# Last token group's epilogue spread over three engines, with the final output tile handled in halves, and SBUF tensors reordered

A Trainium2 kernel in raw Bass, reviewed for correctness before it was run.

## The reference

~~~python
import numpy as np
import jax
import jax.numpy as jnp
def _softmax(x, axis=-1):
    return jax.nn.softmax(x, axis=axis)
def _gelu(x):
    return jax.nn.gelu(x, approximate=True)
def _silu(x):
    return jax.nn.silu(x)
def _sigmoid(x):
    return jax.nn.sigmoid(x)
def _layernorm(x, axis=-1, eps=1e-05):
    m = jnp.mean(x, axis=axis, keepdims=True)
    v = jnp.var(x, axis=axis, keepdims=True)
    return (x - m) / jnp.sqrt(v + eps)
def _scatter_add(tgt, idx, src, axis=0):
    return tgt.at[idx].add(src)
def _segment_sum(src, seg, n):
    return jax.ops.segment_sum(src, seg, n)
kernel_name = 'mk_adaln_ffn_d1_seqx_r4_b4e9ee'
def setup_inputs(seed: int=0):
    np.random.seed(seed)
    _w = jnp.asarray
    def _rec_inputs():
        import jax
        import jax.numpy as jnp
        _rk = jax.random.key(seed)
        x = -8.015e-05 + 0.9999 * jax.random.normal(jax.random.fold_in(_rk, 1), (32, 64, 512), jnp.float32)
        _lenS = 64 - jax.random.randint(jax.random.fold_in(_rk, 7), (32,), 0, max(1, 64 // 4) + 1, jnp.int32)
        _lenS2 = 64 - jax.random.randint(jax.random.fold_in(_rk, 8), (32,), 0, max(1, 64 // 4) + 1, jnp.int32)
        cond_1024 = 0.00191187 + 0.999416 * jax.random.normal(jax.random.fold_in(_rk, 11), (32, 256), jnp.float32)
        return (x, cond_1024)
    x, cond_1024 = _rec_inputs()
    def _L0_cond_setup():
        import jax, jax.numpy as jnp
        import numpy as np
        B, N, V_DIM, Q_DIM = (64, 100, 512, 256)
        key = jax.random.key(seed)
        k1, k2, k3, k4 = jax.random.split(key, 4)
        v = jax.random.normal(k1, (B, N, V_DIM), dtype=jnp.float32)
        q = jax.random.normal(k2, (B, Q_DIM), dtype=jnp.float32)
        W3 = jax.random.normal(k3, (Q_DIM, V_DIM), dtype=jnp.float32) * (1.0 / np.sqrt(Q_DIM))
        b3 = jnp.zeros((V_DIM,), dtype=jnp.float32)
        W2 = jax.random.normal(k4, (V_DIM, V_DIM), dtype=jnp.float32) * (1.0 / np.sqrt(V_DIM))
        b2 = jnp.zeros((V_DIM,), dtype=jnp.float32)
        return {'v': v, 'q': q, 'W3': W3, 'b3': b3, 'W2': W2, 'b2': b2}
    _L0_cond_all = _L0_cond_setup()
    _L0_cond_in = {k: v for k, v in _L0_cond_all.items() if k in ('W3', 'b3', 'W2', 'b2')}
    del _L0_cond_all
    def _L0_ffn_setup():
        import jax, jax.numpy as jnp
        import numpy as np
        DIM = 512
        HIDDEN = 2048
        GROUP = 64
        def _ternary_weight(w, group_size):
            wb = w.astype(jnp.bfloat16)
            wg = wb.reshape(-1, group_size)
            scale = jnp.clip(jnp.mean(jnp.abs(wg), axis=-1, keepdims=True), 1e-08, None)
            q = jnp.clip(jnp.round(wg / scale), -1.0, 1.0)
            qs = (q * scale).reshape(w.shape).astype(w.dtype)
            return w + jax.lax.stop_gradient(qs - w)
        def _rms_norm(x):
            eps = jnp.asarray(jnp.finfo(x.dtype).eps, x.dtype)
            ms = jnp.mean(jnp.square(x), axis=-1, keepdims=True)
            return x * jax.lax.rsqrt(ms + eps)
        key = jax.random.key(seed)
        k_x, k_fc, k_proj = jax.random.split(key, 3)
        x = jax.random.normal(k_x, (4, 1024, DIM), dtype=jnp.float32)
        W_fc = jax.random.normal(k_fc, (HIDDEN, DIM), dtype=jnp.float32) / np.sqrt(DIM)
        W_proj = jax.random.normal(k_proj, (DIM, HIDDEN), dtype=jnp.float32) / np.sqrt(HIDDEN)
        return {'x': x, 'W_fc': W_fc, 'W_proj': W_proj}
    _L0_ffn_all = _L0_ffn_setup()
    _L0_ffn_in = {k: v for k, v in _L0_ffn_all.items() if k in ('W_fc', 'W_proj')}
    del _L0_ffn_all
    return {'x': x, 'cond_1024': cond_1024, 'L0_cond_W3': _L0_cond_in['W3'], 'L0_cond_b3': _L0_cond_in['b3'], 'L0_cond_W2': _L0_cond_in['W2'], 'L0_cond_b2': _L0_cond_in['b2'], 'L0_ffn_W_fc': _L0_ffn_in['W_fc'], 'L0_ffn_W_proj': _L0_ffn_in['W_proj']}
def reference(x, cond_1024, L0_cond_W3, L0_cond_b3, L0_cond_W2, L0_cond_b2, L0_ffn_W_fc, L0_ffn_W_proj):
    import jax
    import jax.numpy as jnp
    def _L0_cond_ref(v, q, W3, b3, W2, b2):
        import jax, jax.numpy as jnp
        import numpy as np
        B, N, V_DIM, Q_DIM = (64, 100, 512, 256)
        q_emb = jax.nn.relu(q @ W3 + b3)
        n = v.shape[1]
        v_sum = jnp.sum(v, axis=1, keepdims=True)
        x = (n * v + v_sum) * q_emb[:, None, :]
        return jax.nn.relu(x @ W2 + b2)
    def _L0_ffn_ref(x, W_fc, W_proj):
        import jax, jax.numpy as jnp
        import numpy as np
        DIM = 512
        HIDDEN = 2048
        GROUP = 64
        def _ternary_weight(w, group_size):
            wb = w.astype(jnp.bfloat16)
            wg = wb.reshape(-1, group_size)
            scale = jnp.clip(jnp.mean(jnp.abs(wg), axis=-1, keepdims=True), 1e-08, None)
            q = jnp.clip(jnp.round(wg / scale), -1.0, 1.0)
            qs = (q * scale).reshape(w.shape).astype(w.dtype)
            return w + jax.lax.stop_gradient(qs - w)
        def _rms_norm(x):
            eps = jnp.asarray(jnp.finfo(x.dtype).eps, x.dtype)
            ms = jnp.mean(jnp.square(x), axis=-1, keepdims=True)
            return x * jax.lax.rsqrt(ms + eps)
        w1 = _ternary_weight(W_fc, GROUP)
        h = jnp.einsum('bsd,hd->bsh', x, w1)
        h = jnp.square(jax.nn.relu(h))
        hn = _rms_norm(h)
        w2 = _ternary_weight(W_proj, GROUP)
        return jnp.einsum('bsh,dh->bsd', hn, w2)
    x = x + _L0_ffn_ref(_L0_cond_ref(x, cond_1024, L0_cond_W3, L0_cond_b3, L0_cond_W2, L0_cond_b2), L0_ffn_W_fc, L0_ffn_W_proj)
    return x
_drawn_inputs = setup_inputs
def setup_inputs(seed=0):
    import zlib
    import numpy as np
    out = dict(_drawn_inputs(seed))
    spreads = {'L0_cond_b3': (0.0, 0.1), 'L0_cond_b2': (0.0, 0.1)}
    factors = {}
    for name, (base, spread) in spreads.items():
        noise = np.random.default_rng([zlib.crc32(name.encode()), seed]).standard_normal(out[name].shape)
        drawn = base * np.exp(spread * noise) if base else spread * noise
        out[name] = jnp.asarray(drawn.astype(out[name].dtype))
    for name, factor in factors.items():
        out[name] = (out[name] * factor).astype(out[name].dtype)
    return out
~~~

## The kernel before

This version passed the check below.

~~~python
from contextlib import ExitStack
import concourse.bass as bass
from concourse import mybir
ALU = mybir.AluOpType
ACT = mybir.ActivationFunctionType
AX = mybir.AxisListType
F32 = mybir.dt.float32
F32R = mybir.dt.float32r
BF16 = mybir.dt.bfloat16
P = 128
BANK = 512
TERN_GROUP = 64
MIN_SCALE = 1e-8
RMS_EPS = 2.0 ** -23
RAW_RING = 3
READ_RING = 3
RING = 2
ACC_RING = 3
SQ_RING = 2
AHEAD = 2
QUAD = 32
WARM_UP = 5
def wait(engine, semaphore, count):
    if count > 0:
        engine.wait_ge(semaphore, count)
def adaln_ffn(
    nc: bass.Bass,
    x: bass.AP,
    cond: bass.AP,
    w_q: bass.AP,
    b_q: bass.AP,
    w_v: bass.AP,
    b_v: bass.AP,
    w_fc: bass.AP,
    w_proj: bass.AP,
    out: bass.AP,
):
    BATCHES, N, D = x.shape
    Q = cond.shape[1]
    H = w_fc.shape[0]
    GROUPS = BATCHES * N // BANK
    TT = BANK // P
    KD = D // P
    KQ = Q // P
    HJ = H // P
    GB = BANK // N
    SG = 2 * BANK // TERN_GROUP
    UNITS = GROUPS * KD
    TILES = GROUPS * HJ
    assert D == BANK and GROUPS == 4 and TT == 4 and KD == 4
    def fc_pair(a):
        return w_fc[2 * a * P:2 * (a + 1) * P, :].rearrange("(i p) d -> p i d", p=P), 2 * a
    def proj_pair(c, a):
        return (w_proj[2 * a * P:2 * (a + 1) * P, c * BANK:(c + 1) * BANK].rearrange("(i p) h -> p i h", p=P),
                HJ + KD * c + 2 * a)
    PAIRS = []
    for c in range(HJ // TT):
        PAIRS += [fc_pair(2 * c), fc_pair(2 * c + 1), proj_pair(c, 0), proj_pair(c, 1)]
    def ready_pairs(at):
        return [first for _, first in PAIRS].index(at // 2 * 2) + 1
    SUMS_AT = 2
    STEP_AT_UNIT = {0: 0, 1: 1, 3: 2, 4: 3, 5: 4, 7: 5, 8: 6, 9: 7, 11: 8, 12: 9, 13: 10, 15: 11}
    STEP_AT_TILE = {1: 12, 3: 13, 5: 14, 7: 15}
    KEEP_AT_TILE = {8: 14, 9: 15}
    x_rows = x.rearrange("b n d -> (b n) d").rearrange("(g t p) d -> g p t d", p=P, t=TT)
    out_rows = out.rearrange("b n d -> (b n) d").rearrange("(g t p) d -> g t p d", p=P, t=TT)
    with ExitStack() as ctx:
        def sb(name, shape, dt):
            return ctx.enter_context(nc.sbuf_tensor(name, shape, dt))
        def psum(name, shape, dt):
            return ctx.enter_context(nc.psum_tensor(name, shape, dt))
        def sem(name):
            return ctx.enter_context(nc.semaphore(name))
        w_t = sb("w_t", [P, 2 * HJ, BANK], F32R)
        h0_hi = sb("h0_hi", [P, KD, GROUPS * BANK], F32R)
        h0_lo = sb("h0_lo", [P, KD, GROUPS * BANK], F32R)
        x1_t = sb("x1_t", [P, RING, KD, BANK], F32)
        x_sb = sb("x_sb", [P, TT, D], F32)
        wv_sb = sb("wv_sb", [P, KD, D], F32)
        raw = sb("raw", [P, RAW_RING, 2 * BANK], F32)
        w_abs = sb("w_abs", [P, READ_RING, 2 * BANK], BF16)
        w_sign = sb("w_sign", [P, READ_RING, 2 * BANK], BF16)
        w_scale = sb("w_scale", [P, RING, 2 * BANK], BF16)
        w_tern = sb("w_tern", [P, RING, 2 * BANK], BF16)
        w_turned = sb("w_turned", [P, 2 * TT, P], BF16)
        h0_f = sb("h0_f", [P, RING, BANK], F32)
        sum_mat = sb("sum_mat", [P, P], F32)
        ident_f = sb("ident_f", [P, P], F32)
        ones = sb("ones", [P, 1], F32)
        y_hi = sb("y_hi", [P, RING, BANK], F32R)
        y_lo = sb("y_lo", [P, RING, BANK], F32R)
        q_t = sb("q_t", [P, KD, BATCHES], F32)
        bq_t = sb("bq_t", [P, KD], F32)
        bv_t = sb("bv_t", [P, KD], F32)
        abs_sum = sb("abs_sum", [P, SG], F32)
        scale = sb("scale", [P, RING, SG], BF16)
        mean_sq = sb("mean_sq", [P, TT], F32)
        root = sb("root", [P, TT], F32)
        rstd = sb("rstd", [P, TT], F32)
        wq_sb = x1_t[:, 1, 0:KQ, :]
        cond_sb = h0_f[0:BATCHES, 0, 0:Q]
        cond_t = h0_f[:, 1, 0:KQ * BATCHES].rearrange("p (k b) -> p k b", k=KQ)
        x_res = x_sb
        rstd0 = h0_f[:, 0, 0:TT]
        rsq = h0_f[:, 0, TT:2 * TT]
        half = h0_f[:, 0, 2 * TT:3 * TT]
        quad_mat = h0_f[:, 1, 0:P]
        part_sq = h0_f[:, 0, P:P + BANK // QUAD]
        o_sb = x1_t[:, 0]
        relu_y = x1_t[:, 1, 0:RING, :]
        y = x1_t[:, 1, RING:2 * RING, :]
        y_sq = wv_sb[:, 0:SQ_RING, :]
        sq_acc = wv_sb[:, SQ_RING, :]
        ps_out = psum("ps_out", [P, TT, BANK], F32)
        ps_acc = psum("ps_acc", [P, ACC_RING, BANK], F32)
        ps_x = psum("ps_x", [P, BANK], F32)
        ps_sq = ps_x[:, 0:BANK // QUAD]
        ident_ready = sem("ident_ready")
        consts_ready = sem("consts_ready")
        quad_made = sem("quad_made")
        cleared = sem("cleared")
        cond_loaded = sem("cond_loaded")
        wq_loaded = sem("wq_loaded")
        bias_loaded = sem("bias_loaded")
        wv_loaded = [sem(f"wv_loaded{i}") for i in range(KD)]
        x0_loaded = [sem(f"x0_loaded{t}") for t in range(TT)]
        x_loaded = sem("x_loaded")
        res_loaded = sem("res_loaded")
        raw_loaded = [sem(f"raw_loaded{i}") for i in range(RAW_RING)]
        condt_done = sem("condt_done")
        condt_ready = sem("condt_ready")
        q_done = sem("q_done")
        q_ready = sem("q_ready")
        xt_done = sem("xt_done")
        x1_ready = sem("x1_ready")
        h0_done = sem("h0_done")
        h0_relued = sem("h0_relued")
        h0_hi_done = sem("h0_hi_done")
        h0_split = sem("h0_split")
        abs_ready = sem("abs_ready")
        sign_ready = sem("sign_ready")
        sum_ready = sem("sum_ready")
        scale_ready = sem("scale_ready")
        spread_ready = sem("spread_ready")
        masked = sem("masked")
        picked = sem("picked")
        tern_ready = sem("tern_ready")
        turned = sem("turned")
        wt_ready = sem("wt_ready")
        hid_done = sem("hid_done")
        relued = sem("relued")
        y_ready = sem("y_ready")
        sq_ready = sem("sq_ready")
        sq_added = sem("sq_added")
        hi_done = sem("hi_done")
        split = sem("split")
        projected = sem("projected")
        tile_summed = sem("tile_summed")
        sq_summed = sem("sq_summed")
        part_summed = sem("part_summed")
        mean_ready = sem("mean_ready")
        root_ready = sem("root_ready")
        newton = sem("newton")
        rstd_ready = sem("rstd_ready")
        finished = sem("finished")
        stored = sem("stored")
        block = ctx.enter_context(nc.Block())
        def projected_at(v):
            g, j = v // HJ, v % HJ
            return (tile_summed, TT * (g + 1)) if j == HJ - 1 else (projected, (HJ - 1) * g + j + 1)
        def add_squares(engine, v):
            g, j = v // HJ, v % HJ
            engine.wait_ge(sq_ready, v + 1)
            if j == 1:
                wait(engine, part_summed, g)
                engine.tensor_tensor(sq_acc[:], y_sq[:, (v - 1) % SQ_RING, :], y_sq[:, v % SQ_RING, :], ALU.add
                                     ).then_inc(sq_added, 2)
            else:
                engine.wait_ge(sq_added, v)
                engine.tensor_tensor(sq_acc[:], sq_acc[:], y_sq[:, v % SQ_RING, :], ALU.add).then_inc(sq_added, 1)
        @block.sync
        def _(sp):
            def load_pair(i):
                wait(sp, sign_ready, i - RAW_RING + 1)
                sp.dma_start(raw[:, i % RAW_RING, :].rearrange("p (i w) -> p i w", i=2), PAIRS[i][0]
                             ).then_inc(raw_loaded[i % RAW_RING], 16)
            def turn_pair(i):
                sp.wait_ge(tern_ready, i + 1)
                wait(sp, wt_ready, i)
                sp.dma_start_transpose(out=w_turned[:], in_=w_tern[:, i % RING, :]).then_inc(turned, 16)
            def load_wv(i):
                cols = slice(i * P, (i + 1) * P)
                sp.dma_start(wv_sb[:, :, cols], w_v[:, cols].rearrange("(k p) d -> p k d", p=P)
                             ).then_inc(wv_loaded[i], 16)
            def load_x(g):
                sp.wait_ge(xt_done, KD * g)
                sp.dma_start(x_sb[:], x_rows[g]).then_inc(x_loaded, 16)
            def load_res(g):
                if g == 0:
                    sp.wait_ge(xt_done, KD * GROUPS)
                else:
                    sp.wait_ge(finished, TT * g)
                sp.dma_start(x_res[:], x_rows[g]).then_inc(res_loaded, 16)
            sp.dma_start(cond_sb, cond).then_inc(cond_loaded, 16)
            for t in range(TT):
                sp.dma_start(x_sb[:, t, :], x_rows[0, :, t, :]).then_inc(x0_loaded[t], 16)
            load_wv(0)
            load_pair(0)
            load_wv(1)
            load_pair(1)
            load_wv(2)
            load_x(1)
            load_wv(3)
            load_pair(2)
            load_pair(3)
            for i in range(len(PAIRS)):
                if i + RAW_RING + 1 < len(PAIRS):
                    load_pair(i + RAW_RING + 1)
                turn_pair(i)
                if i == 1:
                    load_x(2)
                if i == 4:
                    load_x(3)
                if i == 9:
                    load_res(0)
            for g in range(GROUPS):
                for t in range(TT):
                    sp.wait_ge(finished, TT * g + t + 1)
                    sp.dma_start(out_rows[g, t], o_sb[:, t, :]).then_inc(stored, 16)
                if g + 1 < GROUPS:
                    load_res(g + 1)
            sp.wait_ge(stored, 16 * TT * GROUPS)
        @block.tensor
        def _(pe):
            def sum_x_block(t, k):
                return pe.matmul(ps_out[:, k, t * P:(t + 1) * P], x_sb[:, t, k * P:(k + 1) * P], sum_mat[:],
                                 start=True, stop=True)
            def sum_x(g):
                pe.wait_ge(x_loaded, 16 * g)
                pe.wait_ge(x1_ready, KD * g)
                for k in range(KD):
                    for t in range(TT):
                        last = sum_x_block(t, k)
                    last.then_inc(xt_done, 1)
            def make_h0(u):
                g, m = u // KD, u % KD
                if g == 0:
                    pe.wait_ge(wv_loaded[m], 16)
                wait(pe, h0_relued, u - ACC_RING + 1)
                for k in range(KD):
                    if m == 0:
                        pe.wait_ge(x1_ready, KD * g + k + 1)
                    last = pe.matmul(ps_acc[:, u % ACC_RING, :], wv_sb[:, k, m * P:(m + 1) * P], x1_t[:, g % RING, k, :],
                                     start=(k == 0), stop=(k == KD - 1))
                last.then_inc(h0_done, 1)
            def hidden(v):
                g, j = v // HJ, v % HJ
                if v < ACC_RING:
                    pe.wait_ge(h0_relued, UNITS + v - ACC_RING + 1)
                else:
                    pe.wait_ge(relued, v - ACC_RING + 1)
                if g == 0 and j % 2 == 0:
                    pe.wait_ge(wt_ready, ready_pairs(j))
                if j == 0:
                    pe.wait_ge(h0_split, KD * (g + 1))
                for k in range(KD):
                    for part in (h0_hi, h0_lo):
                        last = pe.matmul(ps_acc[:, (UNITS + v) % ACC_RING, :], w_t[:, j, k * P:(k + 1) * P],
                                         part[:, k, g * BANK:(g + 1) * BANK],
                                         start=(k == 0 and part is h0_hi), stop=(k == KD - 1 and part is h0_lo))
                last.then_inc(hid_done, 1)
            def project_tile(v, t):
                g, j = v // HJ, v % HJ
                w = w_t[:, HJ + j, :]
                if j == 0:
                    wait(pe, finished, TT * (g - 1) + t + 1)
                for part in (y_hi, y_lo):
                    last = pe.matmul(ps_out[:, t, :], part[:, v % RING, t * P:(t + 1) * P], w,
                                     start=(j == 0 and part is y_hi), stop=(j == HJ - 1 and part is y_lo))
                if j == HJ - 1:
                    last.then_inc(tile_summed, 1)
                return last
            def project(v):
                g, j = v // HJ, v % HJ
                if g == 0 and j % TT == 0:
                    pe.wait_ge(wt_ready, ready_pairs(HJ + KD * (j // TT) + 2))
                pe.wait_ge(split, v + 1)
                for t in range(TT):
                    last = project_tile(v, t)
                if j < HJ - 1:
                    last.then_inc(projected, 1)
            def project_last_two():
                pe.wait_ge(split, TILES - 1)
                project_tile(TILES - 2, 0)
                project_tile(TILES - 2, 1)
                pe.wait_ge(split, TILES)
                project_tile(TILES - 1, 0)
                project_tile(TILES - 1, 1)
                for t in range(2, TT):
                    project_tile(TILES - 2, t)
                    project_tile(TILES - 1, t)
            def sum_squares(g):
                if g == GROUPS - 1:
                    pe.wait_ge(sq_added, HJ * (g + 1))
                    for t in range(TT):
                        last = pe.matmul(ps_sq[:, t:t + 1], sq_acc[:, t * P:(t + 1) * P], ones[:], start=True, stop=True)
                    last.then_inc(sq_summed, 1)
                    return
                pe.wait_ge(quad_made, 2 * P // QUAD)
                pe.wait_ge(part_summed, g + 1)
                pe.matmul(ps_sq, quad_mat, part_sq[:], start=True, stop=True).then_inc(sq_summed, 1)
            pe.wait_ge(ident_ready, 1)
            for i in range(WARM_UP):
                pe.matmul(ps_acc[:, 1, 0:P], ident_f[:], ident_f[:], start=True, stop=True)
            pe.wait_ge(cond_loaded, 16)
            for k in range(KQ):
                last = pe.transpose(ps_acc[:, 0, k * BATCHES:(k + 1) * BATCHES], cond_sb[:, k * P:(k + 1) * P],
                                    ident_f[0:BATCHES, 0:BATCHES])
            last.then_inc(condt_done, 1)
            for i in range(2):
                pe.matmul(ps_acc[:, 1, 0:P], ident_f[:], ident_f[:], start=True, stop=True)
            pe.wait_ge(consts_ready, 1)
            for t in range(TT):
                if t == TT // 2:
                    pe.wait_ge(condt_ready, 1)
                    pe.wait_ge(wq_loaded, 16)
                    for m in range(KD):
                        for k in range(KQ):
                            last = pe.matmul(ps_x[:, m * BATCHES:(m + 1) * BATCHES], wq_sb[:, k, m * P:(m + 1) * P],
                                             cond_t[:, k, :], start=(k == 0), stop=(k == KQ - 1))
                    last.then_inc(q_done, 1)
                pe.wait_ge(x0_loaded[t], 16)
                for k in range(KD):
                    last = sum_x_block(t, k)
                    if t == TT - 1:
                        last.then_inc(xt_done, 1)
            for u in range(UNITS):
                if u % KD == SUMS_AT and u // KD + 1 < GROUPS:
                    sum_x(u // KD + 1)
                make_h0(u)
            for v in range(AHEAD):
                hidden(v)
            for v in range(TILES - 4):
                hidden(v + AHEAD)
                if v % HJ == HJ - 1:
                    sum_squares(v // HJ)
                project(v)
            hidden(TILES - 2)
            hidden(TILES - 1)
            project(TILES - 4)
            project(TILES - 3)
            sum_squares(GROUPS - 1)
            project_last_two()
        @block.vector
        def _(dve):
            def grouped(a):
                return a.rearrange("p (s w) -> p s w", w=TERN_GROUP)
            def sum_pair(i):
                dve.wait_ge(abs_ready, i + 1)
                wait(dve, scale_ready, i)
                dve.tensor_reduce(abs_sum[:], grouped(w_abs[:, i % READ_RING, :]), AX.X, ALU.add).then_inc(sum_ready, 1)
                dve.wait_ge(sum_ready, i + 1)
                wait(dve, spread_ready, i - RING + 1)
                dve.tensor_scalar(scale[:, i % RING, :], abs_sum[:], 0.5 / TERN_GROUP, MIN_SCALE,
                                  ALU.mult, ALU.max).then_inc(scale_ready, 1)
            def ternary_pair(i):
                mask = w_abs[:, i % READ_RING, :]
                dve.wait_ge(spread_ready, i + 1)
                dve.tensor_tensor(mask, mask, w_scale[:, i % RING, :], ALU.is_gt).then_inc(masked, 1)
                dve.wait_ge(masked, i + 1)
                dve.wait_ge(sign_ready, i + 1)
                dve.tensor_tensor(mask, mask, w_sign[:, i % READ_RING, :], ALU.mult).then_inc(picked, 1)
                dve.wait_ge(picked, i + 1)
                wait(dve, turned, 16 * (i - RING + 1))
                dve.tensor_tensor(w_tern[:, i % RING, :], mask, w_scale[:, i % RING, :], ALU.mult).then_inc(tern_ready, 1)
            def step(i):
                if i + 1 < len(PAIRS):
                    sum_pair(i + 1)
                ternary_pair(i)
            def scale_x(g, k):
                dve.wait_ge(xt_done, KD * g + k + 1)
                wait(dve, h0_done, KD * (g - 1))
                x1 = x1_t[:, g % RING, k, :].rearrange("p (b n) -> p b n", n=N)
                dve.tensor_tensor(x1, ps_out[:, k, :].rearrange("p (b n) -> p b n", n=N),
                                  q_t[:, k, g * GB:(g + 1) * GB].rearrange("p (b o) -> p b o", o=1).to_broadcast([P, GB, N]),
                                  ALU.mult).then_inc(x1_ready, 1)
            def round_h0(u):
                g, m = u // KD, u % KD
                dve.wait_ge(h0_relued, u + 1)
                dve.tensor_copy(h0_hi[:, m, g * BANK:(g + 1) * BANK], h0_f[:, u % RING, :]).then_inc(h0_hi_done, 1)
            def split_y(v):
                dve.wait_ge(y_ready, v + 1)
                if v >= RING:
                    dve.wait_ge(*projected_at(v - RING))
                dve.tensor_copy(y_hi[:, v % RING, :], y[:, v % RING, :]).then_inc(hi_done, 1)
                dve.wait_ge(hi_done, v + 1)
                dve.tensor_tensor(y_lo[:, v % RING, :], y[:, v % RING, :], y_hi[:, v % RING, :], ALU.subtract).then_inc(split, 1)
            def sum_parts(g):
                dve.wait_ge(sq_added, HJ * (g + 1))
                wait(dve, sq_summed, g)
                dve.tensor_reduce(part_sq[:], sq_acc.rearrange("p (j b) -> p j b", b=QUAD), AX.X, ALU.add,
                                  apply_transpose=True).then_inc(part_summed, 1)
            def inverse_root(g):
                dve.wait_ge(sq_summed, g + 1)
                if g == GROUPS - 1:
                    dve.tensor_scalar(mean_sq[:], ps_sq[:, 0:TT], 1.0 / H, RMS_EPS, ALU.mult, ALU.add).then_inc(mean_ready, P // QUAD)
                for q in range(P // QUAD if g < GROUPS - 1 else 0):
                    rows = slice(q * QUAD, (q + 1) * QUAD)
                    dve.tensor_scalar(mean_sq[rows, :], ps_sq[rows, :].rearrange("p (t q) -> p q t", q=P // QUAD)[:, q, :],
                                      1.0 / H, RMS_EPS, ALU.mult, ALU.add).then_inc(mean_ready, 1)
                dve.wait_ge(root_ready, g + 1)
                dve.reciprocal(rstd0[:], root[:]).then_inc(newton, 1)
                dve.wait_ge(newton, 3 * g + 1)
                dve.tensor_tensor(rsq[:], rstd0[:], rstd0[:], ALU.mult).then_inc(newton, 1)
                dve.wait_ge(newton, 3 * g + 2)
                dve.scalar_tensor_tensor(out=half[:], in0=mean_sq[:], scalar=-0.5, in1=rsq[:], op0=ALU.mult,
                                         op1=ALU.mult).then_inc(newton, 1)
                dve.wait_ge(newton, 3 * g + 3)
                dve.scalar_tensor_tensor(out=rstd[:], in0=half[:], scalar=1.5, in1=rstd0[:], op0=ALU.add,
                                         op1=ALU.mult).then_inc(rstd_ready, 1)
            def finish(g):
                dve.wait_ge(rstd_ready, g + 1)
                dve.wait_ge(res_loaded, 16 * (g + 1))
                wait(dve, stored, 16 * TT * g)
                for t in range(TT):
                    dve.wait_ge(tile_summed, TT * g + t + 1)
                    dve.scalar_tensor_tensor(out=o_sb[:, t, :], in0=ps_out[:, t, :], scalar=rstd[:, t:t + 1],
                                             in1=x_res[:, t, :], op0=ALU.mult, op1=ALU.add).then_inc(finished, 1)
            dve.wait_ge(condt_done, 1)
            dve.tensor_copy(cond_t, ps_acc[:, 0, 0:KQ * BATCHES].rearrange("p (k b) -> p k b", k=KQ)).then_inc(condt_ready, 1)
            for k in range(KD):
                dve.wait_ge(q_ready, k + 1)
                scale_x(0, k)
            sum_pair(0)
            for u in range(UNITS):
                g, m = u // KD, u % KD
                if u > 0:
                    round_h0(u - 1)
                if g + 1 < GROUPS and m == SUMS_AT:
                    for k in range(KD):
                        scale_x(g + 1, k)
                if u in STEP_AT_UNIT:
                    step(STEP_AT_UNIT[u])
            round_h0(UNITS - 1)
            for v in range(TILES):
                if v % HJ == AHEAD - 1 and v >= HJ:
                    inverse_root(v // HJ - 1)
                    finish(v // HJ - 1)
                if v == TILES - 2:
                    add_squares(dve, TILES - 1)
                split_y(v)
                if v % HJ == HJ - 1 and v < TILES - 1:
                    sum_parts(v // HJ)
                if v in STEP_AT_TILE:
                    step(STEP_AT_TILE[v])
            inverse_root(GROUPS - 1)
            finish(GROUPS - 1)
        @block.scalar
        def _(act):
            def read_pair(i):
                act.wait_ge(raw_loaded[i % RAW_RING], 16 * (i // RAW_RING + 1))
                wait(act, tern_ready, i - READ_RING + 1)
                act.activation(w_abs[:, i % READ_RING, :], raw[:, i % RAW_RING, :], ACT.Abs, scale=2.0).then_inc(abs_ready, 1)
                act.activation(w_sign[:, i % READ_RING, :], raw[:, i % RAW_RING, :], ACT.Sign).then_inc(sign_ready, 1)
            def spread_pair(i):
                act.wait_ge(scale_ready, i + 1)
                wait(act, tern_ready, i - RING + 1)
                act.activation(w_scale[:, i % RING, :].rearrange("p (s w) -> p s w", w=TERN_GROUP),
                               scale[:, i % RING, :].rearrange("p (s o) -> p s o", o=1).to_broadcast([P, SG, TERN_GROUP]),
                               ACT.Copy).then_inc(spread_ready, 1)
            def keep_pair(i):
                at = PAIRS[i][1]
                act.wait_ge(turned, 16 * (i + 1))
                if at < HJ:
                    act.activation(w_t[:, at:at + 2, :].rearrange("p i w -> p (i w)"),
                                   w_turned[:].rearrange("p b w -> p (b w)"), ACT.Copy).then_inc(wt_ready, 1)
                else:
                    c, first = (at - HJ) // KD, (at - HJ) % KD * P
                    act.activation(w_t[:, HJ + TT * c:HJ + TT * (c + 1), first:first + 2 * P].rearrange("p j (i w) -> p i j w", i=2),
                                   w_turned[:].rearrange("p (i j) w -> p i j w", i=2), ACT.Copy).then_inc(wt_ready, 1)
            def step(i):
                if i > 1:
                    keep_pair(i - 2)
                if i + 2 < len(PAIRS):
                    read_pair(i + 2)
                if i + 1 < len(PAIRS):
                    spread_pair(i + 1)
            def relu_h0(u):
                m = u % KD
                act.wait_ge(h0_done, u + 1)
                wait(act, h0_split, u - RING + 1)
                act.activation(h0_f[:, u % RING, :], ps_acc[:, u % ACC_RING, :], ACT.Relu, bias=bv_t[:, m:m + 1]
                               ).then_inc(h0_relued, 1)
            def hidden_tile(v):
                act.wait_ge(hid_done, v + 1)
                act.activation(relu_y[:, v % RING, :], ps_acc[:, (UNITS + v) % ACC_RING, :], ACT.Relu).then_inc(relued, 1)
                act.wait_ge(relued, v + 1)
                wait(act, split, v - RING + 1)
                act.activation(y[:, v % RING, :], relu_y[:, v % RING, :], ACT.Square).then_inc(y_ready, 1)
                act.wait_ge(y_ready, v + 1)
                wait(act, sq_added, v - SQ_RING + 1)
                act.activation(y_sq[:, v % SQ_RING, :], y[:, v % RING, :], ACT.Square).then_inc(sq_ready, 1)
            def take_root(g):
                act.wait_ge(mean_ready, P // QUAD * (g + 1))
                act.activation(root[:], mean_sq[:], ACT.Sqrt).then_inc(root_ready, 1)
            act.dma_start(bq_t[:], b_q.rearrange("(m p) -> p m", p=P), allow_slow_non_contiguous=True).then_inc(bias_loaded, 16)
            act.dma_start(wq_sb[:], w_q.rearrange("(k p) d -> p k d", p=P)).then_inc(wq_loaded, 16)
            act.dma_start(bv_t[:], b_v.rearrange("(m p) -> p m", p=P), allow_slow_non_contiguous=True).then_inc(bias_loaded, 16)
            act.wait_ge(consts_ready, 1)
            act.activation(root[:, 0:1], ones[:], ACT.Sqrt)
            act.wait_ge(bias_loaded, 32)
            act.wait_ge(q_done, 1)
            for m in range(KD):
                act.activation(q_t[:, m, :], ps_x[:, m * BATCHES:(m + 1) * BATCHES], ACT.Relu,
                               bias=bq_t[:, m:m + 1]).then_inc(q_ready, 1)
            read_pair(0)
            read_pair(1)
            spread_pair(0)
            for u in range(UNITS):
                if u > 0:
                    relu_h0(u - 1)
                if u in STEP_AT_UNIT:
                    step(STEP_AT_UNIT[u])
            relu_h0(UNITS - 1)
            for v in range(TILES):
                if v % HJ == AHEAD - 1 and v >= HJ:
                    take_root(v // HJ - 1)
                hidden_tile(v)
                if v in STEP_AT_TILE:
                    step(STEP_AT_TILE[v])
                if v in KEEP_AT_TILE:
                    keep_pair(KEEP_AT_TILE[v])
            take_root(GROUPS - 1)
        @block.gpsimd
        def _(pool):
            def rest_of_h0(u):
                g, m = u // KD, u % KD
                cols = slice(g * BANK, (g + 1) * BANK)
                pool.wait_ge(h0_hi_done, u + 1)
                pool.tensor_tensor(h0_lo[:, m, cols], h0_f[:, u % RING, :], h0_hi[:, m, cols], ALU.subtract).then_inc(h0_split, 1)
            pool.memset(ident_f[:], 0.0).then_inc(cleared, 1)
            pool.wait_ge(cleared, 1)
            pool.affine_select(out=ident_f[:], in_=ident_f[:], compare_op=ALU.not_equal, fill=1.0, base=0,
                               pattern=[[-1, P]], channel_multiplier=1).then_inc(ident_ready, 1)
            pool.memset(sum_mat[:], 0.0).then_inc(cleared, 1)
            pool.memset(ones[:], 1.0).then_inc(cleared, 1)
            pool.wait_ge(cleared, 3)
            for b in range(P // N):
                pool.memset(sum_mat[b * N:(b + 1) * N, b * N:(b + 1) * N], 1.0).then_inc(cleared, 1)
            pool.wait_ge(cleared, 3 + P // N)
            pool.affine_select(out=sum_mat[:], in_=sum_mat[:], compare_op=ALU.not_equal, fill=float(N + 1), base=0,
                               pattern=[[-1, P]], channel_multiplier=1).then_inc(consts_ready, 1)
            for u in range(UNITS):
                rest_of_h0(u)
            pool.wait_ge(h0_split, UNITS)
            pool.memset(quad_mat, 0.0).then_inc(quad_made, 1)
            for r in range(2 * P // QUAD - 1):
                pool.wait_ge(quad_made, r + 1)
                pool.affine_select(out=quad_mat, in_=quad_mat, compare_op=ALU.not_equal, fill=1.0,
                                   base=QUAD * (r + 1) - P, pattern=[[-1, P]], channel_multiplier=1).then_inc(quad_made, 1)
            for v in range(TILES - 1):
                if v % HJ > 0:
                    add_squares(pool, v)
_INS = ['x', 'cond_1024', 'L0_cond_W3', 'L0_cond_b3', 'L0_cond_W2', 'L0_cond_b2', 'L0_ffn_W_fc', 'L0_ffn_W_proj']
_OUTS = [((32, 64, 512), 'float32')]
def kernel(**inputs):
    import numpy as _np
    import concourse.bacc as _bacc
    from concourse import mybir as _mybir
    from concourse.bass_utils import run_bass_kernel_spmd as _run
    nc = _bacc.Bacc("TRN2", target_bir_lowering=False, num_devices=1)
    arrays, args = {}, []
    for name in _INS:
        a = _np.ascontiguousarray(inputs[name])
        arrays[f"in_{name}_dram"] = a
        args.append(nc.dram_tensor(f"in_{name}_dram", a.shape, _mybir.dt.from_np(a.dtype), kind="ExternalInput").ap())
    for i, (shape, dtype) in enumerate(_OUTS):
        dt = _mybir.dt.from_np(_np.dtype(dtype))
        args.append(nc.dram_tensor(f"out_{i}_dram", shape, dt, kind="ExternalOutput").ap())
    adaln_ffn(nc, *args)
    r = _run(nc, [arrays], core_ids=[0])
    return r.results[0]["out_0_dram"]
~~~

## The change

The change shortens the tail after the last projection matmuls. For the last group, ScalarE scales output tile 0 out of PSUM and GpSimd adds its residual, while VectorE finishes tiles 1 and 2. Tile 3 is projected, finished and stored in two column halves, so that evacuation and the output DMA of the first half can begin while TensorE completes the second. The `y_hi`, `y_lo` and `q_t` tensors also move ahead of the small tensors in SBUF.

~~~diff
--- before.py
+++ after.py
@@ -76,8 +76,10 @@
         h0_lo = sb("h0_lo", [P, KD, GROUPS * BANK], F32R)
         x1_t = sb("x1_t", [P, RING, KD, BANK], F32)
         x_sb = sb("x_sb", [P, TT, D], F32)
         wv_sb = sb("wv_sb", [P, KD, D], F32)
+        y_hi = sb("y_hi", [P, RING, BANK], F32R)
+        y_lo = sb("y_lo", [P, RING, BANK], F32R)
         raw = sb("raw", [P, RAW_RING, 2 * BANK], F32)
         w_abs = sb("w_abs", [P, READ_RING, 2 * BANK], BF16)
         w_sign = sb("w_sign", [P, READ_RING, 2 * BANK], BF16)
         w_scale = sb("w_scale", [P, RING, 2 * BANK], BF16)
@@ -85,12 +87,10 @@
         w_turned = sb("w_turned", [P, 2 * TT, P], BF16)
         h0_f = sb("h0_f", [P, RING, BANK], F32)
         sum_mat = sb("sum_mat", [P, P], F32)
         ident_f = sb("ident_f", [P, P], F32)
+        q_t = sb("q_t", [P, KD, BATCHES], F32)
         ones = sb("ones", [P, 1], F32)
-        y_hi = sb("y_hi", [P, RING, BANK], F32R)
-        y_lo = sb("y_lo", [P, RING, BANK], F32R)
-        q_t = sb("q_t", [P, KD, BATCHES], F32)
         bq_t = sb("bq_t", [P, KD], F32)
         bv_t = sb("bv_t", [P, KD], F32)
         abs_sum = sb("abs_sum", [P, SG], F32)
         scale = sb("scale", [P, RING, SG], BF16)
@@ -162,9 +162,12 @@
         root_ready = sem("root_ready")
         newton = sem("newton")
         rstd_ready = sem("rstd_ready")
         finished = sem("finished")
+        scaled = sem("scaled")
+        last_finished = sem("last_finished")
         stored = sem("stored")
+        HALVES = [slice(c * D // 2, (c + 1) * D // 2) for c in range(2)]
         block = ctx.enter_context(nc.Block())
         def projected_at(v):
             g, j = v // HJ, v % HJ
             return (tile_summed, TT * (g + 1)) if j == HJ - 1 else (projected, (HJ - 1) * g + j + 1)
@@ -222,15 +225,24 @@
                 if i == 4:
                     load_x(3)
                 if i == 9:
                     load_res(0)
-            for g in range(GROUPS):
+            for g in range(GROUPS - 1):
                 for t in range(TT):
                     sp.wait_ge(finished, TT * g + t + 1)
                     sp.dma_start(out_rows[g, t], o_sb[:, t, :]).then_inc(stored, 16)
-                if g + 1 < GROUPS:
-                    load_res(g + 1)
-            sp.wait_ge(stored, 16 * TT * GROUPS)
+                load_res(g + 1)
+            g = GROUPS - 1
+            sp.wait_ge(finished, TT * g + 1)
+            sp.dma_start(out_rows[g, 1], o_sb[:, 1, :]).then_inc(stored, 16)
+            sp.wait_ge(last_finished, 1)
+            sp.dma_start(out_rows[g, 0], o_sb[:, 0, :]).then_inc(stored, 16)
+            sp.wait_ge(finished, TT * g + 2)
+            sp.dma_start(out_rows[g, 2], o_sb[:, 2, :]).then_inc(stored, 16)
+            for c in range(2):
+                sp.wait_ge(finished, TT * g + 3 + c)
+                sp.dma_start(out_rows[g, 3][:, HALVES[c]], o_sb[:, 3, HALVES[c]]).then_inc(stored, 16)
+            sp.wait_ge(stored, 16 * (TT * GROUPS + 1))
         @block.tensor
         def _(pe):
             def sum_x_block(t, k):
                 return pe.matmul(ps_out[:, k, t * P:(t + 1) * P], x_sb[:, t, k * P:(k + 1) * P], sum_mat[:],
@@ -295,11 +307,17 @@
                 project_tile(TILES - 2, 1)
                 pe.wait_ge(split, TILES)
                 project_tile(TILES - 1, 0)
                 project_tile(TILES - 1, 1)
-                for t in range(2, TT):
-                    project_tile(TILES - 2, t)
-                    project_tile(TILES - 1, t)
+                project_tile(TILES - 2, 2)
+                project_tile(TILES - 1, 2)
+                project_tile(TILES - 2, 3)
+                v = TILES - 1
+                for half in HALVES:
+                    for part in (y_hi, y_lo):
+                        last = pe.matmul(ps_out[:, 3, half], part[:, v % RING, 3 * P:4 * P], w_t[:, 2 * HJ - 1, half],
+                                         start=False, stop=(half is HALVES[1] and part is y_lo))
+                    last.then_inc(tile_summed, 1)
             def sum_squares(g):
                 if g == GROUPS - 1:
                     pe.wait_ge(sq_added, HJ * (g + 1))
                     for t in range(TT):
@@ -421,8 +439,19 @@
             def finish(g):
                 dve.wait_ge(rstd_ready, g + 1)
                 dve.wait_ge(res_loaded, 16 * (g + 1))
                 wait(dve, stored, 16 * TT * g)
+                if g == GROUPS - 1:
+                    for t in range(1, TT - 1):
+                        dve.wait_ge(tile_summed, TT * g + t + 1)
+                        dve.scalar_tensor_tensor(out=o_sb[:, t, :], in0=ps_out[:, t, :], scalar=rstd[:, t:t + 1],
+                                                 in1=x_res[:, t, :], op0=ALU.mult, op1=ALU.add).then_inc(finished, 1)
+                    for c in range(2):
+                        dve.wait_ge(tile_summed, TT * g + TT + c)
+                        dve.scalar_tensor_tensor(out=o_sb[:, TT - 1, HALVES[c]], in0=ps_out[:, TT - 1, HALVES[c]],
+                                                 scalar=rstd[:, TT - 1:TT], in1=x_res[:, TT - 1, HALVES[c]],
+                                                 op0=ALU.mult, op1=ALU.add).then_inc(finished, 1)
+                    return
                 for t in range(TT):
                     dve.wait_ge(tile_summed, TT * g + t + 1)
                     dve.scalar_tensor_tensor(out=o_sb[:, t, :], in0=ps_out[:, t, :], scalar=rstd[:, t:t + 1],
                                              in1=x_res[:, t, :], op0=ALU.mult, op1=ALU.add).then_inc(finished, 1)
@@ -530,8 +559,12 @@
                     step(STEP_AT_TILE[v])
                 if v in KEEP_AT_TILE:
                     keep_pair(KEEP_AT_TILE[v])
             take_root(GROUPS - 1)
+            act.wait_ge(rstd_ready, GROUPS)
+            act.wait_ge(tile_summed, TT * (GROUPS - 1) + 1)
+            act.wait_ge(stored, 16 * TT * (GROUPS - 1))
+            act.activation(o_sb[:, 0, :], ps_out[:, 0, :], ACT.Copy, scale=rstd[:, 0:1]).then_inc(scaled, 1)
         @block.gpsimd
         def _(pool):
             def rest_of_h0(u):
                 g, m = u // KD, u % KD
@@ -560,8 +593,11 @@
                                    base=QUAD * (r + 1) - P, pattern=[[-1, P]], channel_multiplier=1).then_inc(quad_made, 1)
             for v in range(TILES - 1):
                 if v % HJ > 0:
                     add_squares(pool, v)
+            pool.wait_ge(scaled, 1)
+            pool.wait_ge(res_loaded, 16 * GROUPS)
+            pool.tensor_tensor(o_sb[:, 0, :], o_sb[:, 0, :], x_res[:, 0, :], ALU.add).then_inc(last_finished, 1)
 _INS = ['x', 'cond_1024', 'L0_cond_W3', 'L0_cond_b3', 'L0_cond_W2', 'L0_cond_b2', 'L0_ffn_W_fc', 'L0_ffn_W_proj']
 _OUTS = [((32, 64, 512), 'float32')]
 def kernel(**inputs):
     import numpy as _np
~~~

## The check

The check is the build for the chip, then a run in the instruction-level simulator with its race detector on. The run must end, and the outputs must be finite and agree with the reference within bounds. The ways it can end:

A. it passes
B. a data race: two accesses to the same memory (SBUF, PSUM or DRAM) that nothing orders, a PSUM bank conflict among them
C. a semaphore race: a wait that different increments can meet, or an increment or clear that is not ordered with a wait and can change what the wait sees
D. deadlock or hang: instructions wait on each other for ever, whether the build finds the cycle, the simulator stops, or the run times out
E. NaN or inf turns up in an output or on the way
F. wrong values: finite, but they differ from the reference by more than the check allows
G. a read of memory that was never written or still holds another tile's data, or an access out of bounds
H. the build refuses the kernel: no space, an operand or instruction that the hardware rules do not allow, or a check of the builder such as low-precision accumulation
I. the chip stops the program with an error

## The review, before the run

**PSUM bank 3, the tile-3 halves (least trusted).** `ps_out` is `[P, TT, BANK]` in F32, so each `ps_out[:, t, :]` is exactly one 2 KiB bank. The new loop in `project_last_two` issues two matmuls into `ps_out[:, 3, 0:256]` and increments `tile_summed`. It then issues two into `ps_out[:, 3, 256:512]` and increments again.

In the last group `tile_summed` goes 13, 14, 15 for tiles 0 to 2, then 16 and 17 for the halves. VectorE's first half waits `dve.wait_ge(tile_summed, TT * g + TT + c)` with c=0, which is 16. Nothing makes the PE's second-half matmuls wait for that read, and the read does not wait for them.

The bytes are disjoint, but bank and partitions are the same. The Trainium skill's PSUM page says a TensorE write and a VectorE read in one bank and quadrant collide even at disjoint columns, and asks that PSUM be guarded by bank.

Timing does not close this. VectorE reaches the first half after the root chain and two 512-column operations, roughly 2.5 µs after the last split. The PE needs about twelve 512-column matmuls' worth of work, also at least 2.5 µs before weight loads. The split exists to overlap the two.

Everywhere else the kernel keeps whole banks apart. `scale_x` reads bank k only after all four blocks of that bank, `project_tile` waits on `finished` per bank, and the warm-up matmuls use `ps_acc` bank 1 while bank 0 is evacuated.

**Tile-3 arithmetic.** `w_t[:, 2 * HJ - 1, half]` is index 31, equal to `HJ + j` for j=15. `start=False` accumulates onto bits set by the earlier full-width matmuls. The local `half` and `v` do not disturb the outer `half` used by `inverse_root`. Values are right if the accesses do not collide.

**PSUM banks 0 to 2.** ScalarE waits `tile_summed` 13 before reading bank 0, and the PE writes only banks 1 to 3 afterwards. VectorE waits 14 and 15 for banks 1 and 2, each already complete. VectorE no longer reads bank 0 in this group. Safe.

**`o_sb[:, 0, :]`.** ScalarE waits `stored` ≥ 192, which is all twelve stores of groups 0 to 2. No group-3 store can count towards that, because the first needs `finished` 13, which comes after VectorE's own wait for 192. GpSimd waits `scaled` 1 and adds in place. SP waits `last_finished` 1 before the store. Safe.

**`x_res` and `rstd`.** GpSimd waits `res_loaded` 64, matching four loads, those of groups 1 to 3 each issued after the previous group's `finished`. ScalarE waits `rstd_ready` 4 and `rstd` is not written again. Safe.

**Counts.** In the last group `finished` goes 13 and 14 for tiles 1 and 2, then 15 and 16 for the halves, matching SP's waits. `stored` ends at 16 × (12 + 5) = 272, equal to `16 * (TT * GROUPS + 1)`. The PE's waits on `finished` stop at 12. `projected_at` is called for no tile later than `TILES - 3`, so the extra increment of `tile_summed` misleads no one.

**Deadlock.** SP's wait for tile 0 before storing tile 2 depends on ScalarE and GpSimd, and through their waits on VectorE's `rstd_ready`, TensorE's `tile_summed` 13 and SP's earlier loads and stores, none of which waits on those stores. There is no cycle.

**Layout and space.** The reorder leaves the sizes unchanged at about 207.7 KiB per partition, which built before. The moved tensors are multiples of 512 bytes. No view crosses a tensor's end, and `out_rows[g, 3][:, HALVES[c]]` is a `[128, 256]` slice.

**Operand rules.** `ACT.Copy` with a `[P, 1]` scale is an ordinary ScalarE operand form. GpSimd touches only SBUF. The arithmetic for tile 0 is the same multiply then add, in F32.

Every suspicion closes except bank 3. A detector that compares only bytes would let the kernel pass.

A 0.32, B 0.58, C 0.02, D 0.01, E 0.01, F 0.01, G 0.01, H 0.03, I 0.01

Forecast: B

## The result

The version failed with a data race.

~~~text
PsumBankConflict: PSUM bank conflict (core 0): DVE READ(ps_out) and the earlier PE WRITE(ps_out) both use PSUM bank 3, partitions 0-31, and nothing orders them: the earlier instruction is PE instruction #1178 and engine DVE is only synchronized with PE instructions through #1176. Two engines may not access one 2048-byte PSUM bank within the same 32-partition quadrant at the same time, reads included and whether or not their bytes overlap (here partitions 0-127 on PE and 0-127 on DVE): the bank is one single-ported RAM per partition and the hardware does not arbitrate. On trn2 the NEFF runs to completion and NRT reports TRAINIUM_NC_ERROR_TYPE_PSUM_COLLISION (NRT_EXEC_COMPLETED_WITH_ERR, code 1004), a colliding read can return corrupted data and a colliding Activation or DVE write is mostly dropped; measured for every pairing of a PE write, an Activation read or write and a DVE read or write in one block, clean across quadrants and across banks. Order the two with a semaphore wait, or put them on different banks. (neuron-cc's scheduler fences such pairs, in a pass concourse does not run; Tile serializes the accesses to each PSUM bank.)
Prior Instruction I-1576 :  PE Matmult out=[dt.float32@ps_out_set+1792:[[2048, 128], [1, 256]]] in=[dt.float32r@w_t_set+16128:[[16384, 128], [1, 256]], dt.float32r@y_lo_set+896:[[1024, 128], [1, 128]]] start_tensor_calc=False stop_tensor_calc=True tile_size=(128, 128) tile_position=(0, 0)  update:S[tile_summed]++1
Current Instruction I-2294 : DVE TensorScalarPtr wait:S[tile_summed]>=16 out=[dt.float32@x1_t_set+1536:[[4096, 128], [1, 256]]] in=[dt.float32@ps_out_set+1536:[[2048, 128], [1, 256]], dt.float32@rstd_set+3:[[4, 128], [1, 1]], dt.float32@x_sb_set+1536:[[2048, 128], [1, 256]]] op0=AluOpType.mult reverse0=False op1=AluOpType.add reverse1=False apply_transpose=False is_tensor_scalar_addr=False is_scalar_tensor_tensor=True is_tensor_tensor_scan=False negate_second_output=False  update:S[finished]++1
~~~

## Why

**The fault.** The last projection tile is now produced in two column halves of a single PSUM bank, and VectorE reads the first half with nothing holding TensorE back from the second.

`ps_out` is `[P, TT, BANK]` in F32. Index 3 is therefore 512 fp32 per partition, exactly one 2 KiB bank, and both entries of `HALVES` lie inside it.

These lines in `project_last_two` set up the conflict:

- `for half in HALVES:`
- `last = pe.matmul(ps_out[:, 3, half], ...)` for `y_hi` and `y_lo`
- `last.then_inc(tile_summed, 1)` after each half

The reader in `finish` is `dve.wait_ge(tile_summed, TT * g + TT + c)`, followed by a read of `ps_out[:, TT - 1, HALVES[c]]`.

**The count.** Groups 0 to 2 leave `tile_summed` at 12. In the last group, tiles 0, 1 and 2 take it to 13, 14 and 15. The first half of tile 3 gives 16 and the second half gives 17. With g=3 and c=0 the wait is 12 + 4 + 0 = 16.

**The message.**

- The DVE instruction carries `wait:S[tile_summed]>=16` and reads `ps_out_set+1536`. That is 3 × 512, the first half.
- The PE instruction writes `ps_out_set+1792`, which is 1536 + 256, the second half. It reads `y_lo` and has `stop_tensor_calc=True`, so it is the last matmul of the loop.
- The tool numbers it #1178 and says DVE is synchronized only through #1176. Counting back, #1177 is the second half's `y_hi` matmul and #1176 is the first half's `y_lo` matmul, the one that raises the count to 16.

The second half's two matmuls are thus unordered with the read. The bytes are disjoint, but the bank and partitions 0-127 are the same, and the tool applies its rule by bank and quadrant.

The version before had one increment per tile. Its wait for 16 meant that every write to bank 3 was over.

**Smallest repair (not run).** Make VectorE wait for both halves before reading either. In the last-group loop, replace the wait with `dve.wait_ge(tile_summed, TT * g + TT + 1)`, which is 17.

The increment to 17 sits on the PE's final matmul. The wait therefore orders every PE write of bank 3 before both reads. This is a real ordering and cures the fault. It keeps the half-width evacuation and the two stores, but gives up the overlap of TensorE with VectorE inside bank 3.

Keeping the overlap with column halves would need the second half in another bank. That is a larger change, because columns 256 to 511 have been accumulating in bank 3 through the last group's earlier hidden blocks (j from 0 to 14).

**Not involved.** The SBUF reordering, the ScalarE and GpSimd path for tile 0, the `stored` total of 16 × 17, and the order of SP's stores play no part in this message.

**Not settled.** The tool reports one conflict and nothing later. The run does not show that the rest of the new tail is clean, nor whether the two accesses overlapped in simulated time. The message speaks only of missing order.

## On a chip

Yes, if the second-half matmuls and the first-half read overlap in time: the Trainium skill's PSUM page measures a TensorE write against a VectorE read of one bank and quadrant on trn2 as a `PSUM_COLLISION`, disjoint columns included, with status 1004 and mostly wrong data in the read. The code permits that overlap, but no chip run of this kernel is shown, so how often it would happen is open.

## The review in hindsight

The review was right. The deciding step was to treat `ps_out[:, 3, :]` as one bank, count `tile_summed` to 16 for the first half and 17 for the second, and then note that "Nothing makes the PE's second-half matmuls wait for that read, and the read does not wait for them." The message names exactly that pair, on bank 3.

The timing paragraph is its weak part. The figure of "at least 2.5 µs" and the VectorE estimate are rough and uncited, and they were not needed: the detector objects to absent ordering, so the count of 16 against 17 was enough.

The 0.32 left on A rested on "A detector that compares only bytes would let the kernel pass", a supposition about the tool. The rule the review itself took from the PSUM page is by bank and quadrant.

## What to carry to other kernels

When a PSUM tile is split so that one engine drains part of it while TensorE fills the rest, check whether the parts share a 2 KiB bank and a 32-partition quadrant. Disjoint columns do not make the accesses safe. Work out which matmul carries the increment that the reader's wait is met by, and list the matmuls into that bank issued after it: each one is unordered with the read unless some other wait, direct or through a chain, orders the two. Replacing one increment per bank with one per half turns a wait that meant "bank finished" into one that does not.
